# A change to a kernel

A Trainium2 kernel in Tile. Each change is traced through the code before it is run; then its result is given, and at the end why.

## The inputs

From the reference program:

~~~python
kernel_name = 'mk_flamingo_gated_d2_seqx_r4_67ae4e'
~~~

The reference program's inputs, by name, type and shape:

~~~text
x: float32 [16, 128, 256]
ctx_1024: float32 [16, 128, 256]
mask_BxS_ik0: int32 [16, 128]
g_xattn: float32 [2]
g_ffn: float32 [2]
L0_xattn_Wq: float32 [256, 256]
L0_xattn_bq: float32 [256]
L0_xattn_Wk: float32 [256, 256]
L0_xattn_bk: float32 [256]
L0_xattn_Wv: float32 [256, 256]
L0_xattn_bv: float32 [256]
L0_xattn_Wo: float32 [256, 256]
L0_xattn_bo: float32 [256]
L0_ffn_Wg: float32 [16, 256]
L0_ffn_W1: float32 [16, 256, 256]
L0_ffn_W2: float32 [16, 128, 256]
L0_ffn_Ws1: float32 [256, 512]
L0_ffn_Ws2: float32 [256, 256]
L1_xattn_Wq: float32 [256, 256]
L1_xattn_bq: float32 [256]
L1_xattn_Wk: float32 [256, 256]
L1_xattn_bk: float32 [256]
L1_xattn_Wv: float32 [256, 256]
L1_xattn_bv: float32 [256]
L1_xattn_Wo: float32 [256, 256]
L1_xattn_bo: float32 [256]
L1_ffn_router_w: float32 [256, 8]
L1_ffn_router_b: float32 [8]
L1_ffn_W1: float32 [8, 256, 1024]
L1_ffn_b1: float32 [8, 1024]
L1_ffn_W2: float32 [8, 1024, 256]
L1_ffn_b2: float32 [8, 256]
~~~

## The kernel

This version passes the check below. Parts that the changes do not touch are left out, as marked.

~~~python
from contextlib import ExitStack
import concourse.bass as bass
import concourse.tile as tile
from concourse import mybir
from concourse.masks import make_identity
from concourse._compat import with_exitstack
F32 = mybir.dt.float32
I32 = mybir.dt.int32
AF = mybir.ActivationFunctionType
ALU = mybir.AluOpType
AX = mybir.AxisListType
PSUM = bass.MemoryType.PSUM
ENGINES = {mybir.EngineType.PE, mybir.EngineType.DVE, mybir.EngineType.Activation}
P = 128
NEG = -1.0e30
EPS = 1e-5
@with_exitstack
def kernel_body(ctx: ExitStack, tc: tile.TileContext, a: dict, out: bass.AP):
    nc = tc.nc
    NB, S, D = a["x"].shape
    assert S == P
    T = NB * S
    KD = D // P
    H, HD = 16, 16
    HH = H // KD
    HQ = HH // 2
    VW = 2 * HD
    GB = 4
    NG = NB // GB
    GT = GB * S
    E0, F0 = a["L0_ffn_W2"].shape[0], a["L0_ffn_W2"].shape[1]
    E1, F1 = a["L1_ffn_W1"].shape[0], a["L1_ffn_W1"].shape[2]
    FC1 = F1 // P
    QK_SCALE = 0.25
    NT1 = 2 * T // P + E1 - 1
    NA = (2 * (T - 2 * GT) - E1 * (P - 1) + P - 1) // P
    NL = 3
    NH = 2 * T // P + E1 // 2
    RW = D + 4
    UN = 4
    NP0 = -(-(2 * T // P + E0 - 1) // UN) * UN
    LE = 2 * F0 * KD
    const = ctx.enter_context(tc.tile_pool(name="const", bufs=1))
    res = ctx.enter_context(tc.tile_pool(name="res", bufs=1))
    x0p = ExitStack()
    wp = ctx.enter_context(tc.tile_pool(name="wp", bufs=1))
    small = ctx.enter_context(tc.tile_pool(name="small", bufs=3))
    ps_a = ctx.enter_context(tc.tile_pool(name="ps_a", bufs=2, space=PSUM))
    ps_t = ctx.enter_context(tc.tile_pool(name="ps_t", bufs=2, space=PSUM))
    ps_o = ctx.enter_context(tc.tile_pool(name="ps_o", bufs=2, space=PSUM))
    def psum_a(name):
        return ps_a.tile([P, 2, 512], F32, tag="a", name=name)
    def psum_t(name):
        return ps_t.tile([P, 512], F32, tag="t", name=name)
    def psum_o(name):
        return ps_o.tile([P, 512], F32, tag="o", name=name)
    x_sb = res.tile([P, NB, D], F32, name="x_sb")
    rsp, kvs = ExitStack(), ExitStack()
    rowp = rsp.enter_context(tc.tile_pool(name="rowp", bufs=2, side="right"))
    kvp = kvs.enter_context(tc.tile_pool(name="kvp", bufs=2, side="right"))
    xnp = x0p.enter_context(tc.tile_pool(name="xnp", bufs=1))
    w0p = x0p.enter_context(tc.tile_pool(name="w0p", bufs=1))
    at0 = ExitStack()
    ap0 = at0.enter_context(tc.tile_pool(name="at0", bufs=2))
    xnT = xnp.tile([P, KD, T], F32, name="xnT")
    def load_x(g):
        nc.sync.dma_start(
            x_sb[:, g * GB : (g + 1) * GB, :],
            a["x"][g * GB : (g + 1) * GB].rearrange("b p d -> p b d"),
        )
    def load_cols(name, shape, engine, pool=None):
        t = (pool or const).tile(shape, a[name].dtype, name=f"c_{name}", bufs=1)
        engine.dma_start(t, a[name])
        return t
    def load_row(name, n, engine, pool=None):
        t = (pool or const).tile([P, n], F32, name=f"r_{name}", bufs=1)
        engine.dma_start(t, a[name].rearrange("(o n) -> o n", o=1).broadcast_to([P, n]))
        return t
    def load_w(name, n, engine, pool=None, at=None):
        t = at
        if t is None:
            t = (pool or wp).tile([P, KD, n], F32, name=f"w_{name}", bufs=1)
        engine.dma_start(t, a[name].rearrange("(k p) n -> p k n", p=P))
        return t
    def load_attn(layer, eng, pool, at={}):
# ... lines 86 to 93 left out
        w["bv"] = pool.tile([P, KD], F32, name=f"c_{pre}bv", bufs=1)
# ... lines 95 to 98 left out
    slot = {
        s: kvp.tile([P, E1 * D], F32, name=f"slot_{s}", bufs=1)
        for s in ("cn", "kq0", "kq1", "v0", "v1", "w", "y")
    }
    HS = E1 * D // 2
# ... lines 104 to 114 left out
    yb0 = tc.dram_tile([NP0 * P, D], F32, name="yb0")
# ... lines 116 to 124 left out
    ident = const.tile([P, P], F32, name="ident")
    make_identity(nc, ident)
    expo = const.tile([P, 2], F32, name="expo")
    nc.gpsimd.memset(expo, -0.5)
    heads = const.tile([P, HQ], F32, name="heads")
# ... lines 130 to 140 left out
    causal = const.tile([P, P], F32, name="causal")
# ... lines 142 to 146 left out
    causal_b = const.tile([P, P], mybir.dt.bfloat16, name="causal_b")
    nc.vector.tensor_copy(causal_b, causal)
    ident_b = const.tile([P, P], mybir.dt.bfloat16, name="ident_b")
    nc.vector.tensor_copy(ident_b, ident)
    rank = const.tile([P, E0], F32, name="rank")
# ... lines 152 to 155 left out
    tri = const.tile([P, P], F32, name="tri")
# ... lines 157 to 161 left out
    ones = const.tile([P, P], F32, name="ones")
    nc.gpsimd.memset(ones, 1.0)
    tokid = const.tile([P, NB], I32, name="tokid")
    nc.gpsimd.iota(tokid, pattern=[[S, NB]], base=0, channel_multiplier=1)
    pidx0 = xnp.tile([P, NP0], F32, name="pidx0")
# ... lines 167 to 170 left out
    low0 = xnp.tile([P, E0, E0], F32, name="low0")
# ... lines 172 to 176 left out
    eidx = const.tile([P, E1], F32, name="eidx")
# ... lines 178 to 181 left out
    ebase = const.tile([P, E1], F32, name="ebase")
# ... lines 183 to 186 left out
    iidx = const.tile([P, NT1], F32, name="iidx")
# ... lines 188 to 191 left out
    low = const.tile([P, E1, E1], F32, name="low")
# ... lines 193 to 205 left out
    tgx = const.tile([P, 2], F32, name="tgx")
    tgf = const.tile([P, 2], F32, name="tgf")
    mask_d = tc.dram_tile([NB, S], F32, name="mask_d")
    def load_mask():
        mask_i = load_cols("mask", [P, NB], nc.sync)
        qscale = const.tile([P, NB], F32, name="qscale")
        nc.vector.tensor_scalar(qscale, mask_i, 0.0, QK_SCALE, ALU.not_equal, ALU.mult)
        with nc.allow_non_contiguous_dma(reason="2048 scales, once"):
            nc.sync.dma_start(mask_d.rearrange("b s -> s b"), qscale)
    def norm_stats(b, mv, i):
        st = small.tile([P, 6], F32, tag="st", name=f"st_{b}")
        nc.vector.bn_stats(st, x_sb[:, b, :])
        nc.vector.bn_aggr(mv[:, i, :], st)
        if i == 1:
            nc.gpsimd.tensor_scalar(mv[:, :, 1], mv[:, :, 1], EPS, None, ALU.add)
            nc.gpsimd.tensor_tensor(mv[:, :, 1], mv[:, :, 1], expo, ALU.pow)
    def norm_turn(b, mv, dst, off, name, rows=None):
        pt = psum_t(f"nt_{name}")
        for j in range(2):
            if rows is None:
                xn = small.tile([P, D], F32, tag="xn", name=f"xn_{name}_{j}")
# ... lines 227 to 238 left out
    def attention(layer, E, w, dispatch):
# ... lines 240 to 242 left out
        def load_kv(g):
            cT = cT_s
            if layer == 0 and g % 2:
                cT = ap0.tile([P, KD, GT], F32, tag="cT", name=f"cT_{g}", bufs=1)
            nc.sync.dma_start(
                cT,
                a["ctxT"][:, g * GT : (g + 1) * GT].rearrange("(k p) t -> p k t", p=P),
            )
            if layer == 0:
                early(g)
            groups[g] = {"cT": cT, "kT": kq_s[g % 2][0], "qT": kq_s[g % 2][1], "v": vz[g % 2]}
        def keys(g, m):
            cT, kT = groups[g]["cT"], groups[g]["kT"]
            ps = psum_o(f"psk_{layer}_{g}_{m}")
            for k in range(KD):
                nc.tensor.matmul(
                    ps, w["Wk"][:, k, m * P : (m + 1) * P], cT[:, k, :],
                    start=(k == 0), stop=(k == KD - 1),
                )
            nc.scalar.activation(kT[:, m, :], ps, AF.Identity, bias=w["bk"][:, m : m + 1])
# ... lines 263 to 278 left out
        def constant():
# ... lines 280 to 288 left out
            t = kvp.tile([P, D], F32, tag="cy", name=f"cy_{layer}", bufs=1)
# ... lines 290 to 292 left out
        def q_stats(g, i):
            mv = small.tile([P, 2, 2], F32, tag="mvq", name=f"mvq_{layer}_{g}_{i}")
            mvq[g, i] = mv
            for j in range(2):
                norm_stats(g * GB + i + j, mv, j)
        def q_turn(g, i):
            norm_turn(
                g * GB + i, mvq.pop((g, i)), nT_s, i * P, f"q{layer}_{g}_{i}"
            )
        def q_product(g, m):
            n = f"{layer}_{g}"
            if m == 0 and layer == 1:
# ... lines 305 to 323 left out
        def add_constant(g):
            xg = x_sb[:, g * GB : (g + 1) * GB, :]
            nc.gpsimd.tensor_tensor(
                xg, xg, w["c"].unsqueeze(1).broadcast_to([P, GB, D]), ALU.add
            )
        kds, sc, mxs, pr, pTs, sums, av, rss, rTs, oTs = ({} for _ in range(10))
        units = [(b, m) for b in range(NB) for m in range(KD)]
        def spread(u):
            b, m = units[u]
            cols = slice((b % GB) * P, (b % GB + 1) * P)
            kd = ap.tile([P, HQ, P], F32, tag="kd", name=f"kd_{layer}_{u}", bufs=3)
            nc.gpsimd.tensor_tensor(
                kd,
                groups[b // GB]["kT"][:, m, cols].unsqueeze(1).broadcast_to([P, HQ, P]),
                heads.unsqueeze(2).broadcast_to([P, HQ, P]),
                ALU.mult,
            )
            kds[u] = kd
        def scores(u):
# ... lines 343 to 359 left out
            mx = small.tile([P, HH], F32, tag="mx", name=f"mx_{layer}_{u}")
            nc.vector.tensor_reduce(mx, s, AX.X, ALU.max, negate=True)
            sc[u], mxs[u] = s, mx
        def exps(u):
            b, m = units[u]
            if m == 0:
                sums[b] = small.tile([P, H], F32, tag="sums", name=f"sums_{layer}_{b}")
            p = ap.tile([P, HH, P], F32, tag="p", name=f"p_{layer}_{u}", bufs=3)
            s, mx = sc.pop(u), mxs.pop(u)
            for h in range(HH):
                nc.scalar.activation(
                    p[:, h, :], s[:, h, :], AF.Exp, bias=mx[:, h : h + 1],
                    accum_out=sums[b][:, m * HH + h : m * HH + h + 1],
                )
            pr[u] = p
        def turn(u):
            p = pr.pop(u)
            pTs[u] = []
            for j in range(2):
# ... lines 379 to 383 left out
                pT = ap.tile([P, 512], F32, tag="pT", name=f"pT_{layer}_{u}_{j}", bufs=4)
# ... lines 385 to 404 left out
        def inverse(b):
            ri = small.tile([P, H], F32, tag="ri", name=f"ri_{layer}_{b}")
            nc.vector.reciprocal(ri, sums.pop(b))
            rs = ap.tile([P, H, HD], F32, tag="rs", name=f"rs_{layer}_{b}", bufs=1)
            nc.vector.tensor_copy(rs, ri.unsqueeze(2).broadcast_to([P, H, HD]))
            rss[b] = rs.rearrange("p h d -> p (h d)")
        def turn_inverse(b):
            rs = rss.pop(b)
            pt = psum_t(f"rt_{layer}_{b}")
            for k in range(KD):
                nc.tensor.transpose(
                    pt[:, k * P : (k + 1) * P], rs[:, k * P : (k + 1) * P], ident
                )
            rT = ap.tile([P, D], F32, tag="rT", name=f"rT_{layer}_{b}", bufs=1)
            nc.scalar.copy(rT, pt[:, :D])
            rTs[b] = rT
        def scale(b):
            oT = ap.tile([P, D], F32, tag="oT", name=f"oT_{layer}_{b}", bufs=1)
            nc.vector.tensor_tensor(oT, av.pop(b)[:, :D], rTs.pop(b), ALU.mult)
            oTs[b] = oT
        mvf = {}
        def output(b):
# ... lines 427 to 437 left out
            if b % 2 == 0:
                mvf[b] = small.tile([P, 2, 2], F32, tag="mvf", name=f"mvf_{layer}_{b}")
            norm_stats(b, mvf[b - b % 2], b % 2)
        routes = {}
        def route_turn(b, pool):
            g, i = b // GB, b % GB
            if i == 0:
                lg = small.tile([P, GB, E], F32, tag=f"lg{layer}", name=f"lg{layer}_{g}", bufs=2)
                routes[g] = [], lg
            rows = rowp.tile([P, 2, RW], F32, tag="rows", name=f"rows{layer}_{b}", bufs=3)
# ... lines 448 to 450 left out
            else:
                dst, t = nTf_s, 0
                if pool is not None:
                    dst = pool.tile([P, KD, 2 * P], F32, tag="nTf", name=f"nTf_{b}", bufs=1)
# ... lines 455 to 474 left out
        def route_send(g):
            rows, lg = routes.pop(g)
            return dispatch(g, lg, rows)
        def route(g, pool):
            for b in range(g * GB, (g + 1) * GB, 2):
                route_turn(b, pool)
                route_product(b)
            for _ in route_send(g):
                pass
        def run(pool, along, leave=False):
            nonlocal ap
            ap = pool
            NU = len(units)
            first, then, last = {}, {}, {}
            senders = {}
            def piece(g):
                if g not in senders:
                    senders[g] = route_send(g)
                next(senders[g], None)
            def put(where, u, fn, *args):
                where.setdefault(u, []).append((fn, args))
            if layer == 0:
# ... lines 497 to 557 left out
    def top2(sc, E, name, nb=NB):
        shape = [P, nb, E]
        def tmp(tag, shp=shape):
            return small.tile(shp, F32, tag=f"{tag}{len(shp)}", name=f"{tag}_{name}", bufs=2)
        rk = rank[:, E0 - E :].unsqueeze(1).broadcast_to(shape)
        cur, found = sc, []
        for i in range(2):
# ... lines 565 to 569 left out
            first = tmp("first", [P, nb])
            nc.vector.tensor_reduce(first, hot, AX.X, ALU.max)
            nc.vector.tensor_tensor(hot, hot, first.unsqueeze(2).broadcast_to(shape), ALU.is_equal)
            found.append((hot, m))
            if i == 0:
                cur = tmp("rest")
                nc.vector.scalar_tensor_tensor(cur, hot, NEG, sc, ALU.mult, ALU.add)
        return found
    zero = xnp.tile([P, RW], F32, name="zero")
    nc.gpsimd.memset(zero, 0.0)
    nc.gpsimd.iota(
        zero[:, D : D + 1].bitcast(I32), pattern=[[0, 1]], base=T, channel_multiplier=1
    )
    xs = tc.dram_tile([E1 * T + P, RW], F32, name="xs")
    w1_0 = w0p.tile([P, E0 * LE], F32, name="w1_0")
    w2_0 = w0p.tile([P, E0 * D], F32, name="w2_0")
    def early(g):
        if g == 0:
            load_x(0)
        if g + 1 < NG:
            load_x(g + 1)
        if g == 1:
            load_mask()
        if g == 2:
            attn_w[1].update(load_attn(1, nc.sync, kvp, weights_in("w")))
        if g == 1:
            nc.sync.dma_start(
                xs0.rearrange("(p r) w -> p r w", p=P),
                zero[:, :D].unsqueeze(1).broadcast_to([P, NP0, D]),
            )
            for e in range(0, E0, 4):
                for k in range(KD):
                    nc.sync.dma_start(
                        w1_0[:, e * LE : (e + 4) * LE].rearrange(
                            "p (e k f) -> p k e f", e=4, k=KD
# ... lines 605 to 608 left out
                    )
                nc.sync.dma_start(
                    w2_0[:, e * D : (e + 4) * D].rearrange("p (e d) -> p e d", e=4),
                    a["L0_ffn_W2"][e : e + 4].rearrange("e p d -> p e d"),
                )
        n = E1 * T // P // 8
        xz = xs.rearrange("(n p) w -> p n w", p=P)
        if g >= 2:
            for i in range((g - 2) * 4, (g - 1) * 4):
                m = n + (i == 7)
                nc.sync.dma_start(
                    xz[:, i * n : i * n + m, :], zero.unsqueeze(1).broadcast_to([P, m, RW])
                )
    st0 = {}
    for name in ("cnt0", "room0", "off0"):
        st0[name] = xnp.tile([P, E0], F32, name=name)
        nc.vector.memset(st0[name], 0.0)
    base0 = xnp.tile([P, 1], F32, name="base0")
    nc.vector.memset(base0, 0.0)
    seen0 = xnp.tile([P, NP0], F32, name="seen0")
    nc.vector.memset(seen0, 0.0)
    to0 = res.tile([P, NG, 2, GB], I32, name="to0")
    gate0 = res.tile([P, NG, 2, GB], F32, name="gate0")
    def send0(g, sc, rows):
        shape = [P, GB, E0]
        row = lambda t: t.unsqueeze(1).broadcast_to(shape)
        def tmp(tag, shp, dt=F32):
            return xnp.tile(shp, dt, tag="z" + tag, name=f"z{tag}_{g}")
# ... lines 637 to 639 left out
        yield
        ps = psum_o(f"rank0_{g}")
        n = GB * E0
        mf = m.rearrange("p b e -> p (b e)")
        nc.tensor.matmul(ps[:, :n], tri, mf, start=True, stop=True)
        nc.tensor.matmul(ps[:, n : 2 * n], ones, mf, start=True, stop=True)
        at = tmp("at", shape)
# ... lines 647 to 650 left out
        yield
        ri = tmp("ri", [P, E0], I32)
        nc.vector.tensor_scalar(ri, cnt, float(P - 1), None, ALU.add)
        nc.vector.tensor_scalar(ri, ri, -P, None, ALU.bitwise_and)
        need = tmp("need", [P, E0])
        nc.vector.tensor_copy(need, ri)
        more = tmp("more", [P, E0])
        nc.vector.tensor_tensor(more, need, room, ALU.subtract)
        lo = tmp("lo", [P, E0, E0])
        nc.vector.tensor_tensor(lo, low0, more.unsqueeze(1).broadcast_to([P, E0, E0]), ALU.mult)
        end = tmp("end", [P, E0])
# ... lines 662 to 686 left out
        )
        part = tmp("part", [P, NP0])
        nc.vector.tensor_reduce(part, big, AX.X, ALU.add)
        nc.vector.tensor_tensor(seen0, seen0, part, ALU.add)
# ... lines 691 to 702 left out
        ex = tmp("ex", shape)
        nc.vector.tensor_tensor(ex, sc, s1.unsqueeze(2).broadcast_to(shape), ALU.subtract)
        nc.scalar.activation(ex, ex, AF.Exp)
        sm = tmp("sm", [P, GB])
# ... lines 707 to 711 left out
        nc.vector.tensor_tensor(gate0[:, g, 1, :], sm, gate0[:, g, 0, :], ALU.mult)
    load_kv, keys, _, _, q_stats, q_turn, q_product, run, _ = attention(0, E0, attn_w[0], send0)
    load_kv(0)
    for m in range(KD):
        keys(0, m)
    for i in range(0, GB, 2):
        q_stats(0, i)
    for i in range(0, GB, 2):
        q_turn(0, i)
    for m in range(KD):
        q_product(0, m)
    run(ap0, lambda b: None)
    at0.close()
    ecol0 = xnp.tile([P, NP0], I32, name="ecol0")
    nc.vector.tensor_copy(ecol0, seen0)
    nc.vector.tensor_scalar(ecol0, ecol0, E0 - 1, 8, ALU.bitwise_and, ALU.logical_shift_left)
    assert E0 == 16 and D == 256
    BECAUSE = "made on the chip from counts, and held to the table's ends there"
    got0 = {}
    def gather0(t):
        g, i = t // GB, t % GB
        rows = min(2 * GT * (g + 1) + (E0 - 1) * P, NP0 * P)
        for c in range(2):
            if g < NG - 1:
                n = (t * 2 + c) % (KD * T // D)
                y = xnT.rearrange("p k (n d) -> p (k n) d", d=D)[:, n, :]
            else:
                y = yg_s[(t * 2 + c) % 4]
            nc.gpsimd.indirect_dma_start(
                out=y, out_offset=None, in_=yb0[:rows, :],
                in_offset=bass.IndirectOffsetOnAxis(ap=to0[:, g, c, i : i + 1], axis=0),
            )
            got0[t, c] = y
    def add0(t):
        g, i = t // GB, t % GB
        for c in range(2):
            nc.vector.scalar_tensor_tensor(
                x_sb[:, t, :], got0.pop((t, c)), gate0[:, g, c, i : i + 1], x_sb[:, t, :],
                ALU.mult, ALU.add,
            )
    with tc.tile_pool(name="f0", bufs=2, reuse_waits="tile") as fp:
        def shared_up(tb):
            hT = fp.tile([P, 2, GT], F32, tag="xT0", name=f"hs_{tb}")
            for c in range(2):
                ps = psum_a(f"pu0_{tb}_{c}")
                for j in range(2):
                    col = (j * 2 + c) * P
# ... lines 759 to 764 left out
                sg = fp.tile([P, GT], F32, tag="sg", name=f"sgs_{tb}_{c}")
                nc.scalar.activation(sg, ps[:, 1, :], AF.Silu)
                nc.vector.tensor_tensor(hT[:, c, :], ps[:, 0, :], sg, ALU.mult)
            return tb, hT
        def shared_down(tb, hT):
            for i in range(0, GB, 2):
                po = psum_o(f"po0_{tb}_{i}")
                for j in range(2):
                    for c in range(2):
                        nc.tensor.matmul(
                            po[:, j * D : (j + 1) * D],
                            hT[:, c, (i + j) * P : (i + j + 1) * P], ws2[:, c, :],
                            start=(c == 0), stop=(c == 1),
                        )
                t = tb * GB + i
                nc.vector.scalar_tensor_tensor(
                    x_sb[:, t : t + 2, :], po.rearrange("p (j d) -> p j d", d=D), tgf[:, 0:1],
                    x_sb[:, t : t + 2, :], ALU.mult, ALU.add,
                )
        def fetch0(u):
            xg = fp.tile([P, UN, D], F32, tag="xg0", name=f"xg0_{u}", bufs=3)
            nc.sync.dma_start(
                xg, xs0[u * UN * P : (u + 1) * UN * P, :].rearrange("(j p) d -> p j d", p=P)
            )
            return xg
        def turn_x0(u, xg):
            xT = fp.tile([P, KD, UN, P], F32, tag="xT0", name=f"xT0_{u}")
            for k in range(KD):
                pt = psum_t(f"xt0_{u}_{k}")
                for j in range(UN):
                    nc.tensor.transpose(
                        pt[:, j * P : (j + 1) * P], xg[:, j, k * P : (k + 1) * P], ident
                    )
                dst = xT[:, k].rearrange("p j t -> p (j t)")
                if k == 0:
                    nc.scalar.copy(dst, pt)
                else:
                    nc.vector.tensor_copy(dst, pt)
            return xT
        def col0(u, j, eng):
            i = u * UN + j
            return nc.values_load(
                ecol0[0:1, i : i + 1], engines=[eng], min_val=0, max_val=(E0 - 1) * D,
                skip_runtime_bounds_check_because=BECAUSE,
            )
        def up0(u, xT):
            ps = psum_a(f"pu0p_{u}")
            for j in range(UN):
                at = nc.snap(col0(u, j, mybir.EngineType.PE) << 1)
                for k in range(KD):
                    nc.tensor.matmul(
                        ps[:, j // 2, (j % 2) * D : (j % 2 + 1) * D], xT[:, k, j, :],
                        w1_0[:, bass.ds(at + k * 2 * F0, 2 * F0)],
                        start=(k == 0), stop=(k == KD - 1),
                    )
            v = ps.rearrange("p a (b h f) -> p (a b) h f", b=2, h=2)
            h = fp.tile([P, UN, F0], F32, tag="sg", name=f"h0_{u}")
            nc.scalar.activation(h, v[:, :, 1, :], AF.Silu)
            nc.vector.tensor_tensor(h, v[:, :, 0, :], h, ALU.mult)
            return h
        def turn_h0(u, h):
            pt = psum_t(f"ht0_{u}")
            for j in range(UN):
                nc.tensor.transpose(pt[:, j * P : (j + 1) * P], h[:, j, :], ident)
            hT = fp.tile([P, UN, P], F32, tag="hT0", name=f"hT0_{u}")
            nc.scalar.copy(hT.rearrange("p j t -> p (j t)"), pt)
            return hT
        def down0(u, hT):
            y = fp.tile([P, UN, D], F32, tag="y0", name=f"y0_{u}")
            for i in range(0, UN, 2):
                po = psum_o(f"po0p_{u}_{i}")
                for j in range(2):
                    at = col0(u, i + j, mybir.EngineType.PE)
                    nc.tensor.matmul(
                        po[:, j * D : (j + 1) * D], hT[:, i + j, :],
                        w2_0[:, bass.ds(at, D)], start=True, stop=True,
                    )
                dst = y[:, i : i + 2, :].rearrange("p j d -> p (j d)")
                if i == 0:
                    nc.scalar.copy(dst, po)
                else:
                    nc.vector.tensor_copy(dst, po)
            nc.sync.dma_start(
                yb0[u * UN * P : (u + 1) * UN * P, :].rearrange("(j p) d -> p j d", p=P), y
            )
        wait = None
        for tb in range(NG):
            s = shared_up(tb)
            if wait is not None:
                shared_down(*wait)
            wait = s
        shared_down(*wait)
        NU = NP0 // UN
        dispatch1 = []
        got = [fetch0(0), fetch0(1)]
        load_kv, keys, vals, constant, q_stats, q_turn, q_product, run, route1 = attention(
            1, E1, attn_w[1], lambda *z: dispatch1[0](*z)
        )
# ... lines 863 to 867 left out
        constant()
        extra = {}
        for g in range(NG - 1):
            last = -(-(2 * GT * (g + 1) + (E0 - 1) * P) // (UN * P))
            for i in range(GB):
                extra.setdefault(last, []).append((gather0, g * GB + i))
                extra.setdefault(min(last + 2 + i // 2, NU), []).append((add0, g * GB + i))
            if g == 0:
                for i in range(2):
                    extra.setdefault(last + 3 + i, []).append((q_stats, 0, 2 * i))
                    extra.setdefault(last + 4 + i, []).append((q_turn, 0, 2 * i))
                    extra.setdefault(last + 6, []).append((q_product, 0, i))
        xT = turn_x0(0, got.pop(0))
        hTs = None
        with tc.manual_schedule(engines=ENGINES):
            for u in range(NU + 1):
                if u + 2 < NU:
                    got.append(fetch0(u + 2))
                h = up0(u, xT) if u < NU else None
                if u + 1 < NU:
                    xT = turn_x0(u + 1, got.pop(0))
                if hTs is not None:
                    down0(u - 1, hTs)
                hTs = turn_h0(u, h) if u < NU else None
                for fn, *args in extra.pop(u, []):
                    fn(*args)
        assert not extra
    x0p.close()
    w1p = ctx.enter_context(tc.tile_pool(name="w1p", bufs=1, reuse_waits="tile"))
    WE = KD * F1
    w1_sb = w1p.tile([P, E1 * WE], F32, name="w1_sb")
    xacc = tc.dram_tile([T + P, D], F32, name="xacc")
    tabp = ctx.enter_context(tc.tile_pool(name="tabp", bufs=1))
    at1 = ExitStack()
    ap1 = at1.enter_context(tc.tile_pool(name="at1", bufs=2, reuse_waits="tile"))
    cnt = res.tile([P, NB + 1, E1], F32, name="cnt")
    nc.vector.memset(cnt[:, 0, :], 0.0)
    def send(g, sc, rows):
        shape = [P, GB, E1]
        row = lambda t: t.unsqueeze(1).broadcast_to(shape)
        def tmp(tag, shp, dt=F32):
            return small.tile(shp, dt, tag=tag, name=f"{tag}_{g}", bufs=2)
# ... lines 910 to 912 left out
        yield
        ps = psum_o(f"rank_{g}")
        n = GB * E1
        mf = m.rearrange("p b e -> p (b e)")
# ... lines 917 to 923 left out
        at = tmp("at", shape)
# ... lines 925 to 929 left out
        ex = tmp("ex", [P, GB])
        nc.vector.tensor_tensor(ex, s2, s1, ALU.subtract)
        nc.scalar.activation(ex, ex, AF.Exp)
        g1 = tmp("g1", [P, GB])
# ... lines 934 to 969 left out
    tables = []
    def cumulate(n, name):
        lo = tabp.tile([P, E1, E1], F32, tag="lo", name=f"lo_{name}")
        nc.vector.tensor_tensor(lo, low, n.unsqueeze(1).broadcast_to([P, E1, E1]), ALU.mult)
        end = tabp.tile([P, E1], F32, name=f"end_{name}")
        nc.vector.tensor_reduce(end, lo, AX.X, ALU.add)
        return end
    def table(n, skip, count, name):
        shape = [P, count, E1]
        bi = lambda t: t.unsqueeze(2).broadcast_to(shape)
        be = lambda t: t.unsqueeze(1).broadcast_to(shape)
        idx = iidx[:, :count]
        end = cumulate(n, name)
        ra = tabp.tile([P, E1], F32, name=f"ra_{name}")
        nc.vector.tensor_tensor(ra, n, end, ALU.subtract)
        if skip is not None:
            nc.vector.tensor_tensor(ra, ra, skip, ALU.add)
        nc.vector.scalar_tensor_tensor(ra, ra, float(P), ebase, ALU.mult, ALU.add)
        big = tabp.tile([P, NT1 - NA, E1], F32, tag="big", name=f"big_{name}")[:, :count]
        nc.vector.tensor_tensor(big, bi(idx), be(end), ALU.is_ge)
        et = tabp.tile([P, count], F32, name=f"et_{name}")
        nc.vector.tensor_reduce(et, big, AX.X, ALU.add)
        hot = tabp.tile([P, count, E1], F32, name=f"hot_{name}")
        nc.vector.tensor_tensor(hot, bi(et), be(eidx), ALU.is_equal)
        row = tabp.tile([P, count], F32, name=f"row_{name}")
        nc.vector.tensor_tensor(big, hot, be(ra), ALU.mult)
        nc.vector.tensor_reduce(row, big, AX.X, ALU.add)
        nc.vector.scalar_tensor_tensor(row, idx, float(P), row, ALU.mult, ALU.add)
        none = tabp.tile([P, count], F32, name=f"none_{name}")
        nc.vector.tensor_scalar(none, et, float(E1), float(2 * E1 * T), ALU.is_ge, ALU.mult)
        nc.vector.tensor_tensor(row, row, none, ALU.add)
        nc.vector.tensor_scalar(row, row, float(E1 * T), None, ALU.min)
        row_i = tabp.tile([P, count], I32, name=f"rowi_{name}")
        nc.vector.tensor_copy(row_i, row)
        col_i = tabp.tile([P, count], I32, name=f"coli_{name}")
        nc.vector.tensor_scalar(col_i, et, float(E1 - 1), float(WE), ALU.min, ALU.mult)
        bT = tabp.tile([P, FC1, count], F32, name=f"bT_{name}")
        def biases(c):
            big = tabp.tile([P, NT1 - NA, E1], F32, tag="big", name=f"bb_{name}_{c}")[:, :count]
            b1v = b1_sb.rearrange("p (e c) -> p c e", c=FC1)
            nc.vector.tensor_tensor(big, hot, be(b1v[:, c, :]), ALU.mult)
            nc.vector.tensor_reduce(bT[:, c, :], big, AX.X, ALU.add)
        return (et, col_i, row_i, bT, end), biases
    def more_tiles(end, name):
        m = tabp.tile([P, 1], I32, name=f"more_{name}")
        nc.vector.tensor_scalar(
            m, end[:, E1 - 1 : E1], float(NH - NA), 0.0, ALU.subtract, ALU.max
        )
        return m
    def tiles_of(n, add, name):
        f = tabp.tile([P, E1], F32, name=f"tf_{name}")
        fi = tabp.tile([P, E1], I32, name=f"ti_{name}")
        nc.vector.tensor_scalar(fi, n, float(add), None, ALU.add)
        nc.vector.tensor_scalar(fi, fi, 7, None, ALU.arith_shift_right)
        nc.vector.tensor_copy(f, fi)
        return f
    def full_tiles(n):
        full = tiles_of(n, 0, "a")
        t, biases = table(full, None, NA, "a")
        used = tabp.tile([P, E1], F32, name="used")
        nc.vector.tensor_tensor(used, full, t[-1], ALU.subtract)
        nc.vector.tensor_scalar(used, used, float(NA), 0.0, ALU.add, ALU.max)
        nc.vector.tensor_tensor(used, used, full, ALU.min)
        tables.append((t, used))
        for c in range(FC1):
            if c % 2 == 0:
                yield
            biases(c)
    def rest_tiles(used):
        n = tiles_of(cnt[:, NB, :], P - 1, "b")
        nc.vector.tensor_tensor(n, n, used, ALU.subtract)
        t, biases = table(n, used, NT1 - NA, "b")
        for c in range(FC1):
            biases(c)
        tables.append(t)
        tables.append(more_tiles(t[-1], "b"))
    def load_w2(t):
        c = len(w2_sb)
        nc.sync.dma_start(
            t.rearrange("p (e d) -> p e d", d=D),
            a["L1_ffn_W2"][:, c * P : (c + 1) * P, :].rearrange("e p d -> p e d"),
        )
        w2_sb.append(t)
    for e in range(E1):
        nc.sync.dma_start(
            w1_sb[:, e * WE : (e + 1) * WE].rearrange("p (k f) -> p k f", k=KD),
            a["L1_ffn_W1"][e].rearrange("(k p) f -> p k f", p=P),
        )
    b2_sb = w1p.tile([P, E1 * D], F32, name="b2_sb")
    nc.sync.dma_start(
        b2_sb, a["L1_ffn_b2"].rearrange("(o e) d -> o (e d)", o=1).broadcast_to([P, E1 * D])
    )
    w2_sb = []
    load_w2(w1p.tile([P, E1 * D], F32, name="w2_sb0"))
    dispatch1.append(send)
    def start_sum(b):
        nc.sync.dma_start(xacc[b * P : (b + 1) * P, :], x_sb[:, b, :])
    def beside(b):
        n = NB - GB
        if b == 0:
            gather0(n)
            gather0(n + 1)
        if 1 <= b <= GB:
            add0(n + b - 1)
            if b + 1 < GB:
                gather0(n + b + 1)
        if b >= 3:
            start_sum(b - 3)
        for t in {NB - 3: ("cn", "kq0"), NB - 2: ("v0",), NB - 1: ("y",)}.get(b, ()):
            load_w2(slot[t])
# ... lines 1080 to 1082 left out
    fp = ctx.enter_context(tc.tile_pool(name="f1", bufs=2, reuse_waits="tile"))
    def entry(i, k, eng, top):
        t, j = (tables[0][0], i) if i < NA else (tables[1], i - NA)
        return nc.values_load(
            t[k][0:1, j : j + 1], engines=[eng], min_val=0, max_val=top,
            skip_runtime_bounds_check_because=BECAUSE,
        )
    def of_tile(i, k):
        t, j = (tables[0][0], i) if i < NA else (tables[1], i - NA)
        return t[k][..., j : j + 1]
    def fetch(i):
        at = entry(i, 2, mybir.EngineType.SP, E1 * T)
        xg = fp.tile([P, RW], F32, tag="xg", name=f"xg_{i}", bufs=6)
        ins = nc.sync.dma_start(xg, xs[bass.ds(at, P), :])
        if i < NA - NL:
            tc.add_to_no_dep_group("sent", ins.ins)
        return xg
    def gates(i, xg):
        gate = fp.tile([P, 2], F32, tag="gate", name=f"gate_{i}", bufs=4)
        nc.gpsimd.tensor_scalar(
            gate[:, 1:2], xg[:, D + 1 : D + 2], of_tile(i, 0), None, ALU.is_equal
        )
        nc.gpsimd.tensor_scalar(
            gate[:, 0:1], gate[:, 1:2], xg[:, D + 3 : D + 4], xg[:, D + 2 : D + 3],
            ALU.mult, ALU.add,
        )
        return gate
    def turn_x(i, xg):
        pt = psum_t(f"xt_{i}")
        for k in range(KD):
            nc.tensor.transpose(pt[:, k * P : (k + 1) * P], xg[:, k * P : (k + 1) * P], ident)
        xT = fp.tile([P, D], F32, tag="xT", name=f"xT_{i}")
        nc.vector.tensor_copy(xT, pt[:, :D])
        return xT
    def up1(i, xT):
        at = entry(i, 1, mybir.EngineType.PE, (E1 - 1) * WE)
        ps = psum_a(f"pu1_{i}")
        for j in range(2):
            for k in range(KD):
                nc.tensor.matmul(
                    ps[:, j, :], xT[:, k * P : (k + 1) * P],
                    w1_sb[:, bass.ds(at + (k * F1 + j * 512), 512)],
                    start=(k == 0), stop=(k == KD - 1),
                )
        h = fp.tile([P, F1], F32, tag="h", name=f"h_{i}")
        nc.scalar.copy(h[:, :512], ps[:, 0, :])
        nc.vector.tensor_copy(h[:, 512:], ps[:, 1, :])
        return h
    def turn_h(i, h):
        hT = fp.tile([P, FC1, P], F32, tag="hT", name=f"hT_{i}")
        for j in range(0, FC1, 4):
            pt = psum_t(f"ht_{i}_{j}")
            for c in range(4):
                nc.tensor.transpose(
                    pt[:, c * P : (c + 1) * P], h[:, (j + c) * P : (j + c + 1) * P], ident
                )
            for c in range(4):
                bias = of_tile(i, 3)[:, j + c, :]
                src = pt[:, c * P : (c + 1) * P]
                if j == 0:
                    nc.scalar.activation(hT[:, j + c, :], src, AF.Relu, bias=bias)
                else:
                    nc.vector.tensor_scalar(hT[:, j + c, :], src, bias, 0.0, ALU.add, ALU.max)
        return hT
    def down1(i, hT, xg, gate, dst):
        at = entry(i, 1, mybir.EngineType.PE, (E1 - 1) * WE)
        e256 = nc.snap(at >> 3)
        po = psum_o(f"po1_{i}")
        for c in range(FC1):
            nc.tensor.matmul(
                po[:, :D], hT[:, c, :], w2_sb[c][:, bass.ds(e256, D)],
                start=(c == 0), stop=(c == FC1 - 1),
            )
        at = entry(i, 1, mybir.EngineType.DVE, (E1 - 1) * WE)
        e256 = nc.snap(at >> 3)
        yb = fp.tile([P, D], F32, tag="yb", name=f"yb_{i}")
        nc.vector.tensor_tensor(yb, po[:, :D], b2_sb[:, bass.ds(e256, D)], ALU.add)
        y = fp.tile([P, D], F32, tag="y", name=f"y_{i}")
        nc.scalar.activation(y, yb, AF.Copy, scale=gate[:, 0:1])
        nc.gpsimd.indirect_dma_start(
            out=dst,
            out_offset=bass.IndirectOffsetOnAxis(ap=xg[:, D : D + 1].bitcast(I32), axis=0),
            in_=y, in_offset=None, compute_op=ALU.add,
        )
    xgs = {i: fetch(i) for i in range(3)}
    for _ in senders[NG - 2]:
        pass
    for b in range(NB - 3, NB):
        start_sum(b)
    load_w2(slot["v1"])
    load_w2(slot["w"])
    assert len(w2_sb) == FC1
    order = list(range(NA - NL)) + list(range(NA, NH)) + list(range(NA - NL, NA))
    out_rows = out.rearrange("b p d -> (b p) d")
    def spare_tiles(i0, more):
        with tc.If(more > 0):
            for i in range(NH, NH+2):
                xg = fetch(i)
                gate = gates(i, xg)
                turn_x(i, xg)
    gs = {0: gates(0, xgs[0])}
    xT = turn_x(0, xgs[0])
    hT = None
    for n in range(len(order) + 1):
        i = order[n] if n < len(order) else None
        if n + 3 < len(order):
            xgs[order[n + 3]] = fetch(order[n + 3])
        if n + 4 == NA - NL:
            with tc.high_priority():
                route1(NG - 1, fp)
                rest_tiles(tables[0][1])
        h = up1(i, xT) if i is not None else None
        if n + 1 < len(order):
            j = order[n + 1]
            gs[j] = gates(j, xgs[j])
            xT = turn_x(j, xgs[j])
        if n > 0:
            j = order[n - 1]
            down1(j, hT, xgs.pop(j), gs.pop(j), out_rows if n > len(order) - NL else xacc)
        if n == len(order) - NL:
            spare_tiles(NH, nc.values_load(tables[2][0:1, 0:1], min_val=0, max_val=NT1 - NH))
            nc.sync.dma_start(out_rows, xacc[:T, :])
        hT = turn_h(i, h) if i is not None else None
    kvs.close()
    rsp.close()
def _laid_out(i):
    import numpy as np
    n = {k: np.asarray(v) for k, v in i.items()}
    a = {k: v for k, v in n.items() if k not in ("ctx_1024", "mask_BxS_ik0")}
    d = n["x"].shape[-1]
    a["ctxT"] = n["ctx_1024"].reshape(-1, d).T
    a["mask"] = n["mask_BxS_ik0"].T
    for layer in range(2):
        for s in ("q", "k"):
            a[f"L{layer}_xattn_b{s}"] = n[f"L{layer}_xattn_b{s}"].reshape(-1, P).T
    for s in ("q", "k", "v", "o"):
        a[f"L1_xattn_W{s}"] = n[f"L1_xattn_W{s}"].T
    a["L0_ffn_Wg"] = n["L0_ffn_Wg"].T
    a["L1_ffn_b1"] = n["L1_ffn_b1"].reshape(-1, P).T
    return {k: np.ascontiguousarray(v) for k, v in a.items()}
def kernel(**inputs):
# ... lines 1224 to 1229 left out
    shape = tuple(inputs["x"].shape)
    arrays, args = {}, {}
    for name, v in _laid_out(inputs).items():
        arrays[f"in_{name}_dram"] = v
        args[name] = nc.dram_tensor(
            f"in_{name}_dram", v.shape, _mybir.dt.from_np(v.dtype), kind="ExternalInput"
        ).ap()
    out = nc.dram_tensor(
        "out_0_dram", shape, _mybir.dt.from_np(_np.dtype("float32")), kind="ExternalOutput"
    ).ap()
    with _tile.TileContext(nc) as tc:
        kernel_body(tc, args, out)
    r = _run(nc, [arrays], core_ids=[0])
    return r.results[0]["out_0_dram"]
~~~

## The check

Each version is built for the chip and then run in the instruction-level simulator with its race detector on. The run must end, and the outputs must be finite and agree with the reference within bounds. A version can fail by a data race, a semaphore race, a deadlock, NaN or inf, wrong values, a read of memory that it has not written, or a refusal by the build. The simulator fills memory that was never written with NaN and refuses most reads of bytes that still belong to an earlier tile. Tile gives a tile its slot at its first write; tiles of one tag take their slots in the order in which the code first writes them, while other ready work may be reordered; a deadlock over slots is found when the kernel is built.

## Change 1, to the kernel above

~~~diff
--- before.py
+++ after.py
@@ -34,11 +34,10 @@
     QK_SCALE = 0.25
     NT1 = 2 * T // P + E1 - 1
     NA = (2 * (T - 2 * GT) - E1 * (P - 1) + P - 1) // P
-    NL = 3
-    NH = 2 * T // P + E1 // 2
     RW = D + 4
     UN = 4
     NP0 = -(-(2 * T // P + E0 - 1) // UN) * UN
+    NH0 = -(-(2 * T // P + E0 // 2) // UN)
     LE = 2 * F0 * KD
     const = ctx.enter_context(tc.tile_pool(name="const", bufs=1))
     res = ctx.enter_context(tc.tile_pool(name="res", bufs=1))
@@ -611,6 +610,11 @@
                     w2_0[:, e * D : (e + 4) * D].rearrange("p (e d) -> p e d", e=4),
                     a["L0_ffn_W2"][e : e + 4].rearrange("e p d -> p e d"),
                 )
+        if g == 3:
+            nc.sync.dma_start(
+                yb0[NH0 * UN * P :, :].rearrange("(p r) w -> p r w", p=P),
+                zero[:, :D].unsqueeze(1).broadcast_to([P, NP0 - NH0 * UN, D]),
+            )
         n = E1 * T // P // 8
         xz = xs.rearrange("(n p) w -> p n w", p=P)
         if g >= 2:
@@ -726,6 +730,8 @@
     nc.vector.tensor_copy(ecol0, seen0)
     nc.vector.tensor_scalar(ecol0, ecol0, E0 - 1, 8, ALU.bitwise_and, ALU.logical_shift_left)
     assert E0 == 16 and D == 256
+    more0 = xnp.tile([P, 1], I32, name="more0")
+    nc.vector.tensor_scalar(more0, base0, float(NH0 * UN * P), 0.0, ALU.subtract, ALU.max)
     BECAUSE = "made on the chip from counts, and held to the table's ends there"
     got0 = {}
     def gather0(t):
@@ -781,16 +787,23 @@
                     x_sb[:, t : t + 2, :], po.rearrange("p (j d) -> p j d", d=D), tgf[:, 0:1],
                     x_sb[:, t : t + 2, :], ALU.mult, ALU.add,
                 )
+        kept0 = None
+        def new0(key, make, *args, **kw):
+            if kept0 is None:
+                return make(*args, **kw)
+            if key not in kept0:
+                kept0[key] = make(*args, **kw)
+            return kept0[key]
         def fetch0(u):
-            xg = fp.tile([P, UN, D], F32, tag="xg0", name=f"xg0_{u}", bufs=3)
+            xg = new0("xg", fp.tile, [P, UN, D], F32, tag="xg0", name=f"xg0_{u}", bufs=3)
             nc.sync.dma_start(
                 xg, xs0[u * UN * P : (u + 1) * UN * P, :].rearrange("(j p) d -> p j d", p=P)
             )
             return xg
         def turn_x0(u, xg):
-            xT = fp.tile([P, KD, UN, P], F32, tag="xT0", name=f"xT0_{u}")
+            xT = new0("xT", fp.tile, [P, KD, UN, P], F32, tag="xT0", name=f"xT0_{u}")
             for k in range(KD):
-                pt = psum_t(f"xt0_{u}_{k}")
+                pt = new0(f"t{k}", psum_t, f"xt0_{u}_{k}")
                 for j in range(UN):
                     nc.tensor.transpose(
                         pt[:, j * P : (j + 1) * P], xg[:, j, k * P : (k + 1) * P], ident
@@ -808,7 +821,7 @@
                 skip_runtime_bounds_check_because=BECAUSE,
             )
         def up0(u, xT):
-            ps = psum_a(f"pu0p_{u}")
+            ps = new0("a", psum_a, f"pu0p_{u}")
             for j in range(UN):
                 at = nc.snap(col0(u, j, mybir.EngineType.PE) << 1)
                 for k in range(KD):
@@ -818,21 +831,21 @@
                         start=(k == 0), stop=(k == KD - 1),
                     )
             v = ps.rearrange("p a (b h f) -> p (a b) h f", b=2, h=2)
-            h = fp.tile([P, UN, F0], F32, tag="sg", name=f"h0_{u}")
+            h = new0("h", fp.tile, [P, UN, F0], F32, tag="sg", name=f"h0_{u}")
             nc.scalar.activation(h, v[:, :, 1, :], AF.Silu)
             nc.vector.tensor_tensor(h, v[:, :, 0, :], h, ALU.mult)
             return h
         def turn_h0(u, h):
-            pt = psum_t(f"ht0_{u}")
+            pt = new0("t0", psum_t, f"ht0_{u}")
             for j in range(UN):
                 nc.tensor.transpose(pt[:, j * P : (j + 1) * P], h[:, j, :], ident)
-            hT = fp.tile([P, UN, P], F32, tag="hT0", name=f"hT0_{u}")
+            hT = new0("hT", fp.tile, [P, UN, P], F32, tag="hT0", name=f"hT0_{u}")
             nc.scalar.copy(hT.rearrange("p j t -> p (j t)"), pt)
             return hT
         def down0(u, hT):
-            y = fp.tile([P, UN, D], F32, tag="y0", name=f"y0_{u}")
+            y = new0("y", fp.tile, [P, UN, D], F32, tag="y0", name=f"y0_{u}")
             for i in range(0, UN, 2):
-                po = psum_o(f"po0p_{u}_{i}")
+                po = new0(f"o{i}", psum_o, f"po0p_{u}_{i}")
                 for j in range(2):
                     at = col0(u, i + j, mybir.EngineType.PE)
                     nc.tensor.matmul(
@@ -854,7 +867,7 @@
                 shared_down(*wait)
             wait = s
         shared_down(*wait)
-        NU = NP0 // UN
+        NU = NH0
         dispatch1 = []
         got = [fetch0(0), fetch0(1)]
         load_kv, keys, vals, constant, q_stats, q_turn, q_product, run, route1 = attention(
@@ -869,14 +882,28 @@
         extra = {}
         for g in range(NG - 1):
             last = -(-(2 * GT * (g + 1) + (E0 - 1) * P) // (UN * P))
+            assert last <= NU
             for i in range(GB):
                 extra.setdefault(last, []).append((gather0, g * GB + i))
-                extra.setdefault(min(last + 2 + i // 2, NU), []).append((add0, g * GB + i))
+                if g < NG - 2:
+                    extra.setdefault(last + 2 + i // 2, []).append((add0, g * GB + i))
             if g == 0:
                 for i in range(2):
-                    extra.setdefault(last + 3 + i, []).append((q_stats, 0, 2 * i))
-                    extra.setdefault(last + 4 + i, []).append((q_turn, 0, 2 * i))
-                    extra.setdefault(last + 6, []).append((q_product, 0, i))
+                    extra.setdefault(last + 2 + i, []).append((q_stats, 0, 2 * i))
+                    extra.setdefault(last + 3 + i, []).append((q_turn, 0, 2 * i))
+                    extra.setdefault(last + 5, []).append((q_product, 0, i))
+        late = [extra.pop(u) for u in sorted(extra) if u > NU]
+        def spare_units():
+            nonlocal kept0
+            more = nc.values_load(
+                more0[0:1, 0:1], min_val=0, max_val=(NP0 - NH0 * UN) * P
+            )
+            kept0 = {}
+            with tc.If(more > 0):
+                for u in range(NH0, NP0 // UN):
+                    xg = fetch0(u)
+                    down0(u, turn_h0(u, up0(u, turn_x0(u, xg))))
+            kept0 = None
         xT = turn_x0(0, got.pop(0))
         hTs = None
         with tc.manual_schedule(engines=ENGINES):
@@ -891,7 +918,11 @@
                 hTs = turn_h0(u, h) if u < NU else None
                 for fn, *args in extra.pop(u, []):
                     fn(*args)
+            for fns in late:
+                for fn, *args in fns:
+                    fn(*args)
         assert not extra
+        spare_units()
     x0p.close()
     w1p = ctx.enter_context(tc.tile_pool(name="w1p", bufs=1, reuse_waits="tile"))
     WE = KD * F1
@@ -1010,12 +1041,6 @@
             nc.vector.tensor_tensor(big, hot, be(b1v[:, c, :]), ALU.mult)
             nc.vector.tensor_reduce(bT[:, c, :], big, AX.X, ALU.add)
         return (et, col_i, row_i, bT, end), biases
-    def more_tiles(end, name):
-        m = tabp.tile([P, 1], I32, name=f"more_{name}")
-        nc.vector.tensor_scalar(
-            m, end[:, E1 - 1 : E1], float(NH - NA), 0.0, ALU.subtract, ALU.max
-        )
-        return m
     def tiles_of(n, add, name):
         f = tabp.tile([P, E1], F32, name=f"tf_{name}")
         fi = tabp.tile([P, E1], I32, name=f"ti_{name}")
@@ -1042,7 +1067,6 @@
         for c in range(FC1):
             biases(c)
         tables.append(t)
-        tables.append(more_tiles(t[-1], "b"))
     def load_w2(t):
         c = len(w2_sb)
         nc.sync.dma_start(
@@ -1067,6 +1091,8 @@
     def beside(b):
         n = NB - GB
         if b == 0:
+            for i in range(GB):
+                add0(n - GB + i)
             gather0(n)
             gather0(n + 1)
         if 1 <= b <= GB:
@@ -1094,7 +1120,7 @@
         at = entry(i, 2, mybir.EngineType.SP, E1 * T)
         xg = fp.tile([P, RW], F32, tag="xg", name=f"xg_{i}", bufs=6)
         ins = nc.sync.dma_start(xg, xs[bass.ds(at, P), :])
-        if i < NA - NL:
+        if i < NA:
             tc.add_to_no_dep_group("sent", ins.ins)
         return xg
     def gates(i, xg):
@@ -1144,7 +1170,7 @@
                 else:
                     nc.vector.tensor_scalar(hT[:, j + c, :], src, bias, 0.0, ALU.add, ALU.max)
         return hT
-    def down1(i, hT, xg, gate, dst):
+    def down1(i, hT, xg, gate):
         at = entry(i, 1, mybir.EngineType.PE, (E1 - 1) * WE)
         e256 = nc.snap(at >> 3)
         po = psum_o(f"po1_{i}")
@@ -1160,7 +1186,7 @@
         y = fp.tile([P, D], F32, tag="y", name=f"y_{i}")
         nc.scalar.activation(y, yb, AF.Copy, scale=gate[:, 0:1])
         nc.gpsimd.indirect_dma_start(
-            out=dst,
+            out=xacc,
             out_offset=bass.IndirectOffsetOnAxis(ap=xg[:, D : D + 1].bitcast(I32), axis=0),
             in_=y, in_offset=None, compute_op=ALU.add,
         )
@@ -1172,37 +1198,24 @@
     load_w2(slot["v1"])
     load_w2(slot["w"])
     assert len(w2_sb) == FC1
-    order = list(range(NA - NL)) + list(range(NA, NH)) + list(range(NA - NL, NA))
-    out_rows = out.rearrange("b p d -> (b p) d")
-    def spare_tiles(i0, more):
-        with tc.If(more > 0):
-            for i in range(NH, NH+2):
-                xg = fetch(i)
-                gate = gates(i, xg)
-                turn_x(i, xg)
     gs = {0: gates(0, xgs[0])}
     xT = turn_x(0, xgs[0])
     hT = None
-    for n in range(len(order) + 1):
-        i = order[n] if n < len(order) else None
-        if n + 3 < len(order):
-            xgs[order[n + 3]] = fetch(order[n + 3])
-        if n + 4 == NA - NL:
+    for i in range(NT1 + 1):
+        if i + 3 < NT1:
+            xgs[i + 3] = fetch(i + 3)
+        if i + 4 == NA:
             with tc.high_priority():
                 route1(NG - 1, fp)
                 rest_tiles(tables[0][1])
-        h = up1(i, xT) if i is not None else None
-        if n + 1 < len(order):
-            j = order[n + 1]
-            gs[j] = gates(j, xgs[j])
-            xT = turn_x(j, xgs[j])
-        if n > 0:
-            j = order[n - 1]
-            down1(j, hT, xgs.pop(j), gs.pop(j), out_rows if n > len(order) - NL else xacc)
-        if n == len(order) - NL:
-            spare_tiles(NH, nc.values_load(tables[2][0:1, 0:1], min_val=0, max_val=NT1 - NH))
-            nc.sync.dma_start(out_rows, xacc[:T, :])
-        hT = turn_h(i, h) if i is not None else None
+        h = up1(i, xT) if i < NT1 else None
+        if i + 1 < NT1:
+            gs[i + 1] = gates(i + 1, xgs[i + 1])
+            xT = turn_x(i + 1, xgs[i + 1])
+        if i > 0:
+            down1(i - 1, hT, xgs.pop(i - 1), gs.pop(i - 1))
+        hT = turn_h(i, h) if i < NT1 else None
+    nc.sync.dma_start(out.rearrange("b p d -> (b p) d"), xacc[:T, :])
     kvs.close()
     rsp.close()
 def _laid_out(i):
~~~

### Trace

1. The hunks in order.
- Constants: `NL` and `NH` go; `NH0` is added.
- `early`, `g == 3`: a DMA zeroes the tail of `yb0` from `zero`.
- `more0` is new, an I32 tile computed from `base0`.
- `new0`/`kept0` wrap every tile allocation in `fetch0`, `turn_x0`, `up0`, `turn_h0`, `down0` (tags xg0, xT0, sg, hT0, y0; PSUM tags a, t, o).
- `NU = NH0`.
- `extra`: `add0` of group NG-2 leaves the loop, the clamp to NU goes, and the q steps move one unit earlier. `late` and `spare_units` (a `tc.If`) are added.
- `more_tiles` and `tables[2]` go.
- `beside(0)` gains `add0` for group NG-2.
- `fetch`: the "sent" group covers `i < NA`.
- `down1` always scatters into `xacc`.
- The final loop runs NT1 tiles in order, then one copy to `out`.

2. Constants. The "2048 scales" give T = 2048, NB = 16, NG = 4, GT = 512. D = 256 gives KD = 2, and E0 = 16. NP0 = ceil(47/4)·4 = 48. NH0 = ceil(40/4) = 10, so NU falls from 12 to 10. `at >> 3` maps e·WE to e·256, so WE = 2048 and F1 = 1024. A slot holds a KD×GT tensor pair of 2048 columns, which fits E1 = 8. Then NT1 = 39 and NA = (2048 − 1016 + 127)//128 = 9.

3. The `extra` table. `last` is ceil(2944/512) = 6, ceil(3968/512) = 8 and ceil(4992/512) = 10, so the assert holds.
- Gathers: g0 at 6, g1 at 8, g2 at 10.
- `add0`: g0 at 8, 8, 9, 9; g1 at 10, 10, 11, 11.
- `q_stats(0,0)` at 8, `q_stats(0,2)` at 9; `q_turn` at 9 and 10; `q_product` at 11.
- `late` holds key 11 only: `q_product` twice, then `add0(6)`, `add0(7)`. Every key is popped.

4. Does `q_stats` read `x_sb` before `add0` has written it? Key 8 is first created in the g = 0 pass: `add0(0)`, `add0(1)` are appended in the `i` loop, then `q_stats(0,0)`, then the g1 gathers. Key 9 holds `add0(2)`, `add0(3)`, then `q_turn(0,0)`, then `q_stats(0,2)`. Each statistic follows the adds for its two batches. `q_turn(0,2)` at 10 pops an `mvq` entry made at 9, and `q_product` at 11 follows both turns. The order is kept.

5. Gather destinations. `n = (t*2+c) % (KD*T//D)` with modulus 16. Group 0 uses 0..7, group 1 uses 8..15, group 2 uses 0..7 again. The g2 gathers at unit 10 follow the g0 adds at 8 and 9, so no live data is overwritten. Nothing gathers into 0..7 afterwards, since group 3 uses `yg_s`.

6. Gather sources. In trip u, `down0(u-1)` comes before the extras. For g0, 2944 rows lie within units 0..5 (3072 rows), written by trip 6. For g1, 3968 ≤ 4096. For g2, 4992 ≤ 5120, written by `down0(9)` in trip 10. Group 3 reads `min(6016, 6144)` = 6016 rows. Rows 5120..6143 are zeroed by the new DMA (1024 rows, r = 8, matching `NP0 - NH0*UN`), and `zero` is set before `run`. If `more0 > 0`, the `If` overwrites them. No unwritten row remains, given that `early(3)` is called, as the existing `xz` fill for `g >= 2` requires.

7. `more0`. `base0` is memset and, in lines of `send0` left out, presumably updated; those lines are not printed. The fp32-to-I32 `tensor_scalar` has the form of the removed `more_tiles`, on VectorE with SBUF operands. Its value is at most 47·128 − 5120 = 896, below `max_val` 1024.

8. Tiles inside the `If`. One tile per key serves both units 10 and 11. PSUM tag t has keys t0 and t1, and `turn_h0` reuses t0: two tiles on two slots. Tag o has o0 and o2, two slots; tag a has one. Every earlier tile of these tags has its last reader traced before the `If`: `got` is emptied by `turn_x0(9)` in trip 8, and `hTs` by `down0(9)`. Each kept tile is written before it is read within a unit. No slot cycle forms.

9. The moved `add0` for group 2. This is a moved read, so the owner of its bytes matters. `gather0(8..11)` stores `got0[t,c] = y`, where `y` is a view of `xnT`. `xnT = xnp.tile(...)`, and `xnp` was entered on `x0p`. In the passing code, these adds ran at `min(last+2+i//2, NU)` = 12, inside the `f0` block and before `x0p.close()`. After the change, `if g < NG - 2` skips them, and `beside(0)` runs `add0(n - GB + i)` with n = 12, that is `add0(8..11)`. `beside` is defined after `x0p.close()`, and after `w1p`, `tabp` and `at1` are opened. Its call stands in lines 1080 to 1082, left out, but it cannot precede its definition. So `scalar_tensor_tensor(x_sb[:, t, :], got0.pop((t, c)), ...)` reads a tile whose pool has been closed.

10. What lies in those bytes? `w1p` is opened directly after `x0p.close()`, on the same side, above `small`, where `xnp` stood. `w1_sb` is 8·2048·4 = 64 KiB per partition and `xnT` is 2·2048·4 = 16 KiB, with slots 0..7 its first 8 KiB. The eight `w1_sb` loads, the `b2_sb` load and `load_w2` are all traced before `beside(0)`. The freed range is therefore handed to these tiles, and the read under the name `xnT` addresses bytes now given to `w1p`. Two outcomes follow from the printed lines. Either the builder rejects an access to a tile of a closed pool, or the read goes through and meets bytes owned by another tile, unordered with the weight DMA. The Trainium skill does not say which. The contrast in the code is that group 3, added after the close in both versions, gathers into `yg_s` rather than `xnT`.

11. Remaining places. `start_sum(b-3)` for batches 8..11 comes at b = 11..14, after the adds. In the final loop, `rest_tiles` is traced at i = 5, and `fetch(9)`, the first user of `tables[1]`, at i = 6. `fetch(8)` comes at i = 5 before `route1`; tiles below NA cover rows already sent by groups counted in the first table. Tag xg has at most five live tiles (i−1..i+3) on six slots. Table b has NT1 − NA = 30 entries, index up to 29; empty entries clamp to row E1·T, whose token ids T+p land in the spare rows of `xacc`. The copy to `out` follows all scatters into `xacc` by its read dependency.

12. Weighing. The schedule, gather ranges, `If` block and final loop close. The fault in steps 9 and 10 holds on every schedule: group 2's gathered rows are read from `xnT` after its pool is closed and its space reassigned. A refusal at build time is possible and would come first, but it rests on builder behaviour that is not printed. A race with the `w1_sb` load is the third possibility. By the printed lines, the forecast is a read of bytes that hold another tile's data.

Verdict before the run: it reads memory that it has not written, or goes out of bounds (chance of passing: 7 in 100).

### Result

The version passed the check. It also gave the right result on a Trainium2 chip.

## Why change 1 passed

A near version deadlocked:

~~~text
DeadlockException: Deadlock detected!
Tile gate_36_8872 (needed by I-8866, BassTileConditionalBlock from kernel.py::1178) is waiting for a slot of tag 'gate' of pool 'f1' (bufs=4); only 2 of that tag's slots are held (by gate_6_8746, gate_7_8814), but this control-flow block can't start until as many are free as its body uses.
If the tiles on a line above must be live at the same time, raise bufs= for their tag or give some of them another tag.
  line 1240, in kernel: with _tile.TileContext(nc) as tc:
~~~

From that version to this one (the hunks that bear on the fault; 9 others are left out):

~~~diff
--- before.py
+++ after.py
@@ -782,6 +788,13 @@
                     x_sb[:, t : t + 2, :], ALU.mult, ALU.add,
                 )
+        kept0 = None
+        def new0(key, make, *args, **kw):
+            if kept0 is None:
+                return make(*args, **kw)
+            if key not in kept0:
+                kept0[key] = make(*args, **kw)
+            return kept0[key]
         def fetch0(u):
-            xg = fp.tile([P, UN, D], F32, tag="xg0", name=f"xg0_{u}", bufs=3)
+            xg = new0("xg", fp.tile, [P, UN, D], F32, tag="xg0", name=f"xg0_{u}", bufs=3)
             nc.sync.dma_start(
                 xg, xs0[u * UN * P : (u + 1) * UN * P, :].rearrange("(j p) d -> p j d", p=P)
@@ -789,7 +802,7 @@
             return xg
         def turn_x0(u, xg):
-            xT = fp.tile([P, KD, UN, P], F32, tag="xT0", name=f"xT0_{u}")
+            xT = new0("xT", fp.tile, [P, KD, UN, P], F32, tag="xT0", name=f"xT0_{u}")
             for k in range(KD):
-                pt = psum_t(f"xt0_{u}_{k}")
+                pt = new0(f"t{k}", psum_t, f"xt0_{u}_{k}")
                 for j in range(UN):
                     nc.tensor.transpose(
@@ -809,5 +822,5 @@
             )
         def up0(u, xT):
-            ps = psum_a(f"pu0p_{u}")
+            ps = new0("a", psum_a, f"pu0p_{u}")
             for j in range(UN):
                 at = nc.snap(col0(u, j, mybir.EngineType.PE) << 1)
@@ -819,19 +832,19 @@
                     )
             v = ps.rearrange("p a (b h f) -> p (a b) h f", b=2, h=2)
-            h = fp.tile([P, UN, F0], F32, tag="sg", name=f"h0_{u}")
+            h = new0("h", fp.tile, [P, UN, F0], F32, tag="sg", name=f"h0_{u}")
             nc.scalar.activation(h, v[:, :, 1, :], AF.Silu)
             nc.vector.tensor_tensor(h, v[:, :, 0, :], h, ALU.mult)
             return h
         def turn_h0(u, h):
-            pt = psum_t(f"ht0_{u}")
+            pt = new0("t0", psum_t, f"ht0_{u}")
             for j in range(UN):
                 nc.tensor.transpose(pt[:, j * P : (j + 1) * P], h[:, j, :], ident)
-            hT = fp.tile([P, UN, P], F32, tag="hT0", name=f"hT0_{u}")
+            hT = new0("hT", fp.tile, [P, UN, P], F32, tag="hT0", name=f"hT0_{u}")
             nc.scalar.copy(hT.rearrange("p j t -> p (j t)"), pt)
             return hT
         def down0(u, hT):
-            y = fp.tile([P, UN, D], F32, tag="y0", name=f"y0_{u}")
+            y = new0("y", fp.tile, [P, UN, D], F32, tag="y0", name=f"y0_{u}")
             for i in range(0, UN, 2):
-                po = psum_o(f"po0p_{u}_{i}")
+                po = new0(f"o{i}", psum_o, f"po0p_{u}_{i}")
                 for j in range(2):
                     at = col0(u, i + j, mybir.EngineType.PE)
@@ -870,12 +883,26 @@
         for g in range(NG - 1):
             last = -(-(2 * GT * (g + 1) + (E0 - 1) * P) // (UN * P))
+            assert last <= NU
             for i in range(GB):
                 extra.setdefault(last, []).append((gather0, g * GB + i))
-                extra.setdefault(min(last + 2 + i // 2, NU), []).append((add0, g * GB + i))
+                if g < NG - 2:
+                    extra.setdefault(last + 2 + i // 2, []).append((add0, g * GB + i))
             if g == 0:
                 for i in range(2):
-                    extra.setdefault(last + 3 + i, []).append((q_stats, 0, 2 * i))
-                    extra.setdefault(last + 4 + i, []).append((q_turn, 0, 2 * i))
-                    extra.setdefault(last + 6, []).append((q_product, 0, i))
+                    extra.setdefault(last + 2 + i, []).append((q_stats, 0, 2 * i))
+                    extra.setdefault(last + 3 + i, []).append((q_turn, 0, 2 * i))
+                    extra.setdefault(last + 5, []).append((q_product, 0, i))
+        late = [extra.pop(u) for u in sorted(extra) if u > NU]
+        def spare_units():
+            nonlocal kept0
+            more = nc.values_load(
+                more0[0:1, 0:1], min_val=0, max_val=(NP0 - NH0 * UN) * P
+            )
+            kept0 = {}
+            with tc.If(more > 0):
+                for u in range(NH0, NP0 // UN):
+                    xg = fetch0(u)
+                    down0(u, turn_h0(u, up0(u, turn_x0(u, xg))))
+            kept0 = None
         xT = turn_x0(0, got.pop(0))
         hTs = None
@@ -892,5 +919,9 @@
                 for fn, *args in extra.pop(u, []):
                     fn(*args)
+            for fns in late:
+                for fn, *args in fns:
+                    fn(*args)
         assert not extra
+        spare_units()
     x0p.close()
     w1p = ctx.enter_context(tc.tile_pool(name="w1p", bufs=1, reuse_waits="tile"))
@@ -1068,4 +1092,6 @@
         n = NB - GB
         if b == 0:
+            for i in range(GB):
+                add0(n - GB + i)
             gather0(n)
             gather0(n + 1)
@@ -1173,35 +1199,22 @@
     load_w2(slot["w"])
     assert len(w2_sb) == FC1
-    order = list(range(NA - NL)) + list(range(NA, NH)) + list(range(NA - NL, NA))
-    out_rows = out.rearrange("b p d -> (b p) d")
-    def spare_tiles(i0, more):
-        with tc.If(more > 0):
-            for i in range(NH, NH+3):
-                xg = fetch(i)
-                gate = gates(i, xg)
-                turn_x(i, xg)
     gs = {0: gates(0, xgs[0])}
     xT = turn_x(0, xgs[0])
     hT = None
-    for n in range(len(order) + 1):
-        i = order[n] if n < len(order) else None
-        if n + 3 < len(order):
-            xgs[order[n + 3]] = fetch(order[n + 3])
-        if n + 4 == NA - NL:
+    for i in range(NT1 + 1):
+        if i + 3 < NT1:
+            xgs[i + 3] = fetch(i + 3)
+        if i + 4 == NA:
             with tc.high_priority():
                 route1(NG - 1, fp)
                 rest_tiles(tables[0][1])
-        h = up1(i, xT) if i is not None else None
-        if n + 1 < len(order):
-            j = order[n + 1]
-            gs[j] = gates(j, xgs[j])
-            xT = turn_x(j, xgs[j])
-        if n > 0:
-            j = order[n - 1]
-            down1(j, hT, xgs.pop(j), gs.pop(j), out_rows if n > len(order) - NL else xacc)
-        if n == len(order) - NL:
-            spare_tiles(NH, nc.values_load(tables[2][0:1, 0:1], min_val=0, max_val=NT1 - NH))
-            nc.sync.dma_start(out_rows, xacc[:T, :])
-        hT = turn_h(i, h) if i is not None else None
+        h = up1(i, xT) if i < NT1 else None
+        if i + 1 < NT1:
+            gs[i + 1] = gates(i + 1, xgs[i + 1])
+            xT = turn_x(i + 1, xgs[i + 1])
+        if i > 0:
+            down1(i - 1, hT, xgs.pop(i - 1), gs.pop(i - 1))
+        hT = turn_h(i, h) if i < NT1 else None
+    nc.sync.dma_start(out.rearrange("b p d -> (b p) d"), xacc[:T, :])
     kvs.close()
     rsp.close()
~~~

The rule comes from the message: a `tc.If` block cannot start until as many slots of a tag are free as its body uses. In the near version, `range(NH, NH+3)` takes three `gate` tiles. Of four slots, `gate_6_8746` and `gate_7_8814` are held until `down1` calls traced after the block. Those calls need `turn_h`, whose `t` tiles are first written after the block's own, so they cannot move ahead of it and only two slots can come free. The kernel above, with `NH+2`, fits exactly. That deadlock is found at build and gives no program.

This change removes that block and calls `spare_units()` after the loop, once `down0` has consumed the last tiles. `new0` then returns `kept0[key]` for both units: tag `t` takes two tiles, `o` two and `a` one, each within `bufs=2`. Without it, the body would allocate six `t` tiles and four `o` tiles. That was not run, and nothing shows that it would deadlock: the near version's body allocates three `t` tiles on two slots, and the message names only `gate`.

The other risk is `add0(n - GB + i)`, which reads views of `xnT` after `x0p.close()`. Tile schedules when the `TileContext` exits and releases a tile after all its accessors, so the late adds likely hold those bytes back from any tile of `w1p` placed there. The release after all accessors is Tile's own rule; that it covers a read traced after the pool's `close()` is inferred from the pass. The Trainium skill does not say, and no message names the pair. The chip run was right; whether the `If` body executed is not shown.

The trace in hindsight. The forecast was wrong. Step 9 found the moved read correctly. Step 10 went wrong: "The freed range is therefore handed to these tiles", with the read "unordered with the weight DMA". It assumed that `x0p.close()` frees the bytes at that point of the trace, and it offered only two outcomes. Step 12 added a race, also a failure. A safe outcome was never weighed: the release of `xnT` likely waits on every accessor, the late `add0` included. `reuse_waits="tile"` on `w1p` was printed, and no step looked at it; its name suggests a wait on reused bytes, but its meaning is not shown. The overlap of `w1_sb` with `xnT` was also assumed, since no address is printed. Step 10 admitted that the outcome was unknown, yet step 12 called it a fault that "holds on every schedule". The counts in steps 2 to 9 and 11 recount correctly. Step 8 closed the risk that broke the near version, though it did not state the whole-body rule for a conditional block.

To carry over. When a change adds or moves a `tc.If`, count per tag the slots its body uses against `bufs` less the tiles that the body does not use and whose last reader cannot run until the block has run. When a read moves past a pool's `close()`, check whether the release of the tile still waits on that read before calling it stale.
